# A change to a kernel

A Trainium2 kernel in raw Bass. Each change is traced through the code before it is run; then its result is given, and at the end why.

## The inputs

The reference program's inputs, by name, type and shape:

~~~text
dense_ctx: float32 [512, 16]
ids: int32 [512, 26]
tbl_0: float32 [12500, 32]
tbl_1: float32 [12500, 32]
tbl_2: float32 [1000, 32]
tbl_3: float32 [125000, 32]
tbl_4: float32 [12500, 32]
tbl_5: float32 [125000, 32]
tbl_6: float32 [1000, 32]
tbl_7: float32 [1000, 32]
tbl_8: float32 [12500, 32]
tbl_9: float32 [1000, 32]
tbl_10: float32 [1250, 32]
tbl_11: float32 [12500, 32]
tbl_12: float32 [125000, 32]
tbl_13: float32 [125000, 32]
tbl_14: float32 [1250, 32]
tbl_15: float32 [125000, 32]
tbl_16: float32 [1000, 32]
tbl_17: float32 [12500, 32]
tbl_18: float32 [1250, 32]
tbl_19: float32 [125000, 32]
tbl_20: float32 [12500, 32]
tbl_21: float32 [1250, 32]
tbl_22: float32 [125000, 32]
tbl_23: float32 [1250, 32]
tbl_24: float32 [1250, 32]
tbl_25: float32 [1250, 32]
W_top1: float32 [272, 512]
b_top1: float32 [512]
W_top2: float32 [512, 256]
b_top2: float32 [256]
W_top3: float32 [256, 1]
L0_rec_W1: float32 [128, 26, 26]
L0_rec_b1: float32 [128]
L0_rec_W2: float32 [128, 128, 26]
L0_rec_b2: float32 [128]
~~~

## The kernel

This version passes the check below.

~~~python
from contextlib import ExitStack
import concourse.bass as bass
from concourse import mybir
F32 = mybir.dt.float32
I32 = mybir.dt.int32
ALU = mybir.AluOpType
ACT = mybir.ActivationFunctionType
P = 128
EMB = 32
FIELDS = 26
HALF = FIELDS // 2
SHIFTS = HALF // 2 + 1
WRAP = SHIFTS - 1
HPAIR = HALF * SHIFTS
PAIRS = 2 * HPAIR + 1
C1 = PAIRS - P
C, D = (0, 5), (5, 6)
JLOW = 11
def inside(group, first):
    f0, size = group
    rows = []
    for d in range(size):
        rows.append((first, f0, d, size - d))
        first += size - d
    return rows
PC = inside(C, HPAIR)
PD = inside(D, PC[-1][0] + 1)
PONE = PD[-1][0] + 1
PCD = PONE + 1
PE_ = [PCD + C[1] * D[1], PCD + C[1] * D[1] + JLOW + 1]
assert PONE == P - 1 and PE_[1] + HALF == PAIRS
ONE = FIELDS
JW = FIELDS + 1
J1 = JW - JLOW
H = 128
BATCH = 512
TILES = BATCH // P
QUADS = 4
GROUPS = P // QUADS
GSTEP = 4
STEPS = GROUPS // GSTEP
NSTEP = GSTEP * QUADS
COL_A = P + 64
COL_B = COL_A + HALF
PCOLS = COL_B + HALF + WRAP
M1 = 64 + HALF
GRAM = J1 // 2
GSLOTS = 4
BANDS = [(64, 0, 4, 0), (96, 4, 4, 0), (0, 8, 3, 1), (32, 11, 2, 1)]
K1 = 96 + HALF
PARTS = [(0, 13, COL_A), (13, 20, COL_B), (20, 26, COL_B + 7)]
WARM = 24
D_CTX = 16
N_TOP1 = 512
N_TOP2 = 256
MT1 = N_TOP1 // P
MT2 = N_TOP2 // P
def dlrm_tower(nc, dense_ctx, ids, tables, W_top1, b_top1, W_top2, b_top2, W_top3, W1, b1, W2, b2, out):
    with ExitStack() as ctx:
        def sb(name, shape, dt=F32):
            return ctx.enter_context(nc.sbuf_tensor(name, shape, dt))
        def sem(name):
            return ctx.enter_context(nc.semaphore(name))
        w1 = sb("w1", [P, FIELDS, FIELDS])
        w2 = sb("w2", [P, H, FIELDS])
        wt1 = sb("wt1", [P, 2, N_TOP1])
        wt1c = sb("wt1c", [D_CTX, N_TOP1])
        wt2 = sb("wt2", [P, MT1, N_TOP2])
        vec = sb("vec", [10, P])
        dctx = sb("dctx", [P, TILES, D_CTX])
        ident = sb("ident", [P, P])
        ones = sb("ones", [P, P])
        vecT = sb("vecT", [P, 10])
        b2x32 = sb("b2x32", [P, 1])
        dctxT = sb("dctxT", [D_CTX, BATCH])
        w2t = sb("w2t", [P, FIELDS, H])
        w1ab = sb("w1ab", [P, HALF, HALF])
        w1s = sb("w1s", [P, PAIRS])
        ct = [sb(f"ct{s}", [P, HALF, HALF, HALF]) for s in range(2)]
        folded = sb("folded", [P, FIELDS, PAIRS])
        v0 = sb("v0", [P, FIELDS, H])
        v1 = sb("v1", [P, GRAM, H])
        w1sT0 = sb("w1sT0", [P, H])
        w1c = sb("w1c", [P, GSLOTS, H])
        idx = [sb(f"idx{i}", [P, FIELDS], I32) for i in range(2)]
        rows = sb("rows", [P, FIELDS, EMB])
        prod = sb("prod", [P, GROUPS, PCOLS])
        diag = sb("diag", [P, GROUPS, JW, QUADS])
        t0 = sb("t0", [P, JW, P])
        t1 = sb("t1", [P, GRAM + GSLOTS, P])
        z = [sb(f"z{i}", [P, P]) for i in range(2)]
        h1 = sb("h1", [P, MT1, P])
        h2 = sb("h2", [P, MT2, P])
        y = sb("y", [1, BATCH])
        bank = [ctx.enter_context(nc.psum_tensor(f"bank{i}", [P, 512], F32)) for i in range(8)]
        MOM = [(bank[0], bank[1]), (bank[2], bank[3])]
        Z1, Z2, L1, L2 = bank[4], bank[5], bank[6], bank[7]
        SETUP_BANKS = 6
        s_w1, s_w2, s_vec, s_ctx, s_wt = (sem(n) for n in ("s_w1", "s_w2", "s_vec", "s_ctx", "s_wt"))
        s_idx = [sem(f"s_idx{i}") for i in range(2)]
        s_got = [sem(f"s_got{i}") for i in range(3)]
        s_ident = sem("s_ident")
        s_pad = sem("s_pad")
        s_dv = sem("s_dv")
        s_w1s = sem("s_w1s")
        s_cross = sem("s_cross")
        s_su = sem("s_su")
        s_sf = sem("s_sf")
        s_turn = [sem(f"s_turn{i}") for i in range(3)]
        s_dup = sem("s_dup")
        s_diag = sem("s_diag")
        s_pa = sem("s_pa")
        s_pb = sem("s_pb")
        s_mom = sem("s_mom")
        s_e1 = sem("s_e1")
        s_e0 = sem("s_e0")
        s_eg = sem("s_eg")
        s_z = sem("s_z")
        s_zs = sem("s_zs")
        s_l1 = sem("s_l1")
        s_h1 = sem("s_h1")
        s_l2 = sem("s_l2")
        s_h2 = sem("s_h2")
        s_l3 = sem("s_l3")
        s_y = sem("s_y")
        s_out = sem("s_out")
        s_go = sem("s_go")
        setup = [("vec", 0, 1)]
        setup += [("w2t", j, min(4, FIELDS - j)) for j in range(0, FIELDS, 4)]
        setup += [("fold", j, 2) for j in range(0, FIELDS, 2)]
        setup += [("ctA", x, min(3, HALF - x)) for x in range(0, HALF, 3)]
        setup += [("ctB", x, min(3, HALF - x)) for x in range(0, HALF, 3)]
        setup += [("ctx", 0, TILES)]
        setup += [("wabT", b, n) for _, b, n, _ in BANDS]
        setup += [("w1sT", 0, 2)]
        setup += [("v0", j, min(4, FIELDS - j)) for j in range(HALF, FIELDS, 4)]
        setup += [("v1", x, min(4, J1 - 1 - x)) for x in range(0, J1 - 1, 4)]
        setup += [("v0", j, min(4, HALF - j)) for j in range(0, HALF, 4)]
        where = {}
        for q, (kind, first, n) in enumerate(setup):
            where[kind, first] = q + 1
        done = {kind: where[kind, first] for kind, first, n in setup}
        block = ctx.enter_context(nc.Block())
        @block.sync
        def _(sp):
            ids_v = ids.rearrange("(t p) f -> t p f", p=P)
            for i in range(2):
                sp.dma_start(idx[i][:], ids_v[i]).then_inc(s_idx[i], 16)
            sp.dma_start(w1[:], W1).then_inc(s_w1, 16)
            sp.dma_start(w2[:, 0:H // 2, :], W2[:, 0:H // 2, :]).then_inc(s_w2, 16)
            sp.dma_start(wt1[:], W_top1[0:2 * H, :].rearrange("(c p) n -> p c n", p=P)).then_inc(s_wt, 16)
            sp.dma_start(wt1c[:], W_top1[2 * H:2 * H + D_CTX, :]).then_inc(s_wt, 16)
            sp.dma_start(wt2[:], W_top2.rearrange("(c p) n -> p c n", p=P)).then_inc(s_wt, 16)
            for i in range(2):
                for part, (f0, f1, _) in enumerate(PARTS):
                    sp.wait_ge(s_got[part], 16 * (f1 - f0) * (i + 1))
                sp.dma_start(idx[i][:], ids_v[2 + i]).then_inc(s_idx[i], 16)
            sp.wait_ge(s_y, TILES)
            sp.dma_start(out.rearrange("(o b) c -> o (b c)", o=1), y[:]).then_inc(s_out, 16)
            sp.wait_ge(s_out, 16)
        @block.gpsimd
        def _(pool):
            nc.gpsimd.memset(ones[:], 1.0).then_inc(s_ident, 1)
            pool.wait_ge(s_ident, 1)
            nc.gpsimd.affine_select(out=ident[:], in_=ones[:], compare_op=ALU.is_equal, fill=0.0, base=0,
                                    pattern=[[-1, P]], channel_multiplier=1).then_inc(s_ident, 1)
            with nc.gpsimd.Fori(0, TILES // 2) as u:
                for i in range(2):
                    pool.wait_ge(s_idx[i], u * 16 + 16)
                    for part, (f0, f1, _) in enumerate(PARTS):
                        pool.wait_ge(s_turn[part], u * 2 + i + 1)
                        pool.sem_inc(s_go, 1)
                        for f in range(f0, f1):
                            pool.indirect_dma_start(
                                rows[:, f, :], None, tables[f],
                                bass.IndirectOffsetOnAxis(ap=idx[i][:, f:f + 1], axis=0)).then_inc(s_got[part], 16)
        @block.tensor
        def _(pe):
            pe.sem_inc(s_mom, STEPS)
            pe.sem_inc(s_z, 1)
            pe.wait_ge(s_ident, 2)
            for _ in range(WARM):
                nc.tensor.matmul(L2[:, 0:P], ident[:], ident[:], start=True, stop=True)
            for q, (kind, x0, n) in enumerate(setup):
                ps = bank[q % SETUP_BANKS]
                if q >= SETUP_BANKS:
                    pe.wait_ge(s_sf, q - SETUP_BANKS + 1)
                if kind == "vec":
                    pe.wait_ge(s_vec, 80)
                    mm = nc.tensor.transpose(ps[:, 0:10], vec[:], ident[0:10, 0:10])
                elif kind == "ctx":
                    pe.wait_ge(s_ctx, 16)
                    for i in range(n):
                        mm = nc.tensor.transpose(ps[0:D_CTX, i * P:(i + 1) * P], dctx[:, i, :], ident[:])
                elif kind == "w2t":
                    if x0 == 0:
                        pe.wait_ge(s_w2, 32)
                    for i in range(n):
                        mm = nc.tensor.transpose(ps[:, i * H:(i + 1) * H], w2[:, :, x0 + i], ident[:])
                elif kind == "fold":
                    if x0 == 0:
                        pe.wait_ge(s_w1s, 2)
                        pe.wait_ge(s_sf, done["w2t"])
                    for i in range(n):
                        mm = nc.tensor.matmul(ps[:, i * PAIRS:(i + 1) * PAIRS], w2t[:, x0 + i, :], w1s[:],
                                              start=True, stop=True)
                elif kind in ("ctA", "ctB"):
                    lo = 0 if kind == "ctA" else HALF
                    rhs = w1ab[:] if kind == "ctA" else w1ab[:].rearrange("h b a -> h a b")
                    for i in range(n):
                        mm = nc.tensor.matmul(ps[:, i * HALF * HALF:(i + 1) * HALF * HALF], w2t[:, lo + x0 + i, :], rhs,
                                              start=True, stop=True)
                elif kind == "wabT":
                    for i in range(n):
                        mm = nc.tensor.transpose(ps[0:HALF, i * H:(i + 1) * H], w1ab[:, x0 + i, :], ident[:])
                elif kind == "w1sT":
                    nc.tensor.transpose(ps[:, 0:H], w1s[:, 0:P], ident[:])
                    mm = nc.tensor.transpose(ps[0:C1, H:2 * H], w1s[:, P:PAIRS], ident[:])
                elif kind == "v0":
                    pe.wait_ge(s_cross, 2 if x0 >= HALF else 3)
                    for i in range(n):
                        mm = nc.tensor.transpose(ps[:, i * H:(i + 1) * H], folded[:, x0 + i, 0:P], ident[:])
                elif kind == "v1":
                    for i in range(n):
                        mm = nc.tensor.transpose(ps[0:C1, i * H:(i + 1) * H], folded[:, JLOW + x0 + i, P:PAIRS], ident[:])
                mm.then_inc(s_su, 1)
            pe.wait_ge(s_sf, len(setup))
            pe.wait_ge(s_pad, 1)
            pe.wait_ge(s_wt, 48)
            def moments(t):
                pe.wait_ge(s_diag, t * 12 + 12)
                pe.wait_ge(s_pa, t + 1)
                for s in range(STEPS):
                    m0, m1 = MOM[s % 2]
                    pe.wait_ge(s_pb, t * STEPS + s + 1)
                    if s >= 2:
                        pe.wait_ge(s_e0, t * STEPS + s - 1)
                        pe.wait_ge(s_eg, t * STEPS + s - 1)
                    for g in range(GSTEP):
                        G = s * GSTEP + g
                        mov = diag[:, G, :, :].rearrange("p j r -> p (j r)")
                        nc.tensor.matmul(m0[:, g * P:g * P + JW * QUADS], prod[:, G, 0:P], mov, start=True, stop=True)
                        mm = nc.tensor.matmul(m1[0:M1, g * J1 * QUADS:(g + 1) * J1 * QUADS], prod[:, G, P:P + M1],
                                              mov[:, JLOW * QUADS:], start=True, stop=True)
                    mm.then_inc(s_mom, 1)
            def z2_first(t):
                pe.wait_ge(s_e0, t * STEPS + STEPS)
                for j in range(FIELDS):
                    nc.tensor.matmul(Z2[:, 0:P], v0[:, j, :], t0[:, j, :], start=j == 0, stop=False)
            def z2_rest_z1(t):
                for x in range(GRAM):
                    k = slice(0, C1 if x == GRAM - 1 else 64 + C1)
                    nc.tensor.matmul(Z2[:, 0:P], v1[k, x, :], t1[k, x, :], start=False, stop=x == GRAM - 1)
                nc.tensor.matmul(Z1[:, 0:P], w1sT0[:], t0[:, ONE, :], start=True, stop=False)
                pe.wait_ge(s_eg, t * STEPS + STEPS)
                for x in range(GSLOTS):
                    mm = nc.tensor.matmul(Z1[:, 0:P], w1c[0:K1, x, :], t1[0:K1, GRAM + x, :], start=False,
                                          stop=x == GSLOTS - 1)
                mm.then_inc(s_z, 1)
            def mlp1(t):
                for m in range(MT1):
                    cols = slice(m * P, (m + 1) * P)
                    if m == 0:
                        pe.wait_ge(s_zs, t * 2 + 2)
                    nc.tensor.matmul(L1[:, cols], wt1c[:, cols], dctxT[:, bass.ds(t * P, P)], start=True, stop=False)
                    nc.tensor.matmul(L1[:, cols], wt1[:, 0, cols], z[0][:], start=False, stop=False)
                    mm = nc.tensor.matmul(L1[:, cols], wt1[:, 1, cols], z[1][:], start=False, stop=True)
                mm.then_inc(s_l1, 1)
            def mlp2(t):
                for m in range(MT2):
                    cols = slice(m * P, (m + 1) * P)
                    for c in range(MT1):
                        if m == 0:
                            pe.wait_ge(s_h1, t * MT1 + c + 1)
                        mm = nc.tensor.matmul(L2[:, cols], wt2[:, c, cols], h1[:, c, :], start=c == 0, stop=c == MT1 - 1)
                mm.then_inc(s_l2, 1)
            def mlp3(t):
                pe.wait_ge(s_h2, t * MT2 + MT2)
                for c in range(MT2):
                    mm = nc.tensor.matmul(L1[0:1, 0:P], vecT[:, 8 + c:9 + c], h2[:, c, :], start=c == 0, stop=c == MT2 - 1)
                mm.then_inc(s_l3, 1)
            moments(0)
            z2_first(0)
            z2_rest_z1(0)
            with nc.tensor.Fori(1, TILES) as t:
                moments(t)
                mlp1(t - 1)
                z2_first(t)
                mlp2(t - 1)
                z2_rest_z1(t)
                mlp3(t - 1)
            mlp1(TILES - 1)
            mlp2(TILES - 1)
            mlp3(TILES - 1)
        @block.scalar
        def _(act):
            act.dma_start(w2[:, H // 2:H, :], W2[:, H // 2:H, :]).then_inc(s_w2, 16)
            act.dma_start(vec[0:1, :], b1.rearrange("(o n) -> o n", o=1)).then_inc(s_vec, 16)
            act.dma_start(vec[1:2, :], b2.rearrange("(o n) -> o n", o=1)).then_inc(s_vec, 16)
            act.dma_start(vec[2:6, :], b_top1.rearrange("(o n) -> o n", n=P)).then_inc(s_vec, 16)
            act.dma_start(vec[6:8, :], b_top2.rearrange("(o n) -> o n", n=P)).then_inc(s_vec, 16)
            act.dma_start(vec[8:10, :], W_top3.rearrange("(o n) c -> o (n c)", n=P)).then_inc(s_vec, 16)
            act.dma_start(dctx[:], dense_ctx.rearrange("(t p) c -> p t c", p=P)).then_inc(s_ctx, 16)
            for q, (kind, x0, n) in enumerate(setup):
                ps = bank[q % SETUP_BANKS]
                act.wait_ge(s_su, q + 1)
                if kind == "vec":
                    ins = nc.scalar.copy(vecT[:], ps[:, 0:10])
                elif kind == "ctx":
                    ins = nc.scalar.copy(dctxT[:].rearrange("c (t g r) -> c t r g", t=TILES, r=QUADS),
                                         ps[0:D_CTX, 0:BATCH].rearrange("c (t r g) -> c t r g", t=TILES, r=QUADS))
                elif kind == "w2t":
                    ins = nc.scalar.copy(w2t[:, x0:x0 + n, :], ps[:, 0:n * H].rearrange("p (j h) -> p j h", h=H))
                elif kind == "fold":
                    ins = nc.scalar.copy(folded[:, x0:x0 + n, :],
                                         ps[:, 0:n * PAIRS].rearrange("p (j q) -> p j q", q=PAIRS))
                elif kind in ("ctA", "ctB"):
                    ins = nc.scalar.copy(ct[kind == "ctB"][:, x0:x0 + n, :, :].rearrange("p x b a -> p (x b a)"),
                                         ps[:, 0:n * HALF * HALF])
                elif kind == "wabT":
                    if x0 == 0:
                        act.wait_ge(s_pad, 1)
                    band, slot = next((band, slot) for band, b, _, slot in BANDS if b == x0)
                    ins = nc.scalar.copy(w1c[band:band + HALF, slot:slot + n, :],
                                         ps[0:HALF, 0:n * H].rearrange("p (j h) -> p j h", h=H))
                elif kind == "w1sT":
                    nc.scalar.copy(w1sT0[:], ps[:, 0:H])
                    ins = nc.scalar.copy(w1c[0:C1, 0, :], ps[0:C1, H:2 * H])
                elif kind == "v0":
                    ins = nc.scalar.copy(v0[:, x0:x0 + n, :], ps[:, 0:n * H].rearrange("p (j h) -> p j h", h=H))
                elif kind == "v1":
                    if x0 == 0:
                        act.wait_ge(s_pad, 1)
                    src = ps[0:C1, 0:n * H].rearrange("p (j h) -> p j h", h=H)
                    slot = x0 // 2
                    nc.scalar.copy(v1[0:C1, slot:slot + (n + 1) // 2, :], src[:, 0:n:2, :])
                    ins = nc.scalar.copy(v1[64:64 + C1, slot:slot + n // 2, :], src[:, 1:n:2, :])
                ins.then_inc(s_sf, 1)
            def fill_diag(t):
                act.wait_ge(s_mom, t * STEPS + STEPS)
                for part, (f0, f1, col) in enumerate(PARTS):
                    act.wait_ge(s_turn[part], t + 2)
                    for r in range(QUADS):
                        q = slice(32 * r, 32 * r + 32)
                        nc.scalar.copy(diag[q, :, f0:f1, r], prod[q, :, col:col + f1 - f0]).then_inc(s_diag, 1)
            def copy_moments(t):
                for s in range(STEPS):
                    m0, m1 = MOM[s % 2]
                    n = slice(s * NSTEP, (s + 1) * NSTEP)
                    act.wait_ge(s_mom, t * STEPS + STEPS + s + 1)
                    if s == 0:
                        act.wait_ge(s_z, t + 1)
                    def view(m, p, js, width):
                        return m[0:p, 0:GSTEP * width].rearrange("p (g j r) -> p j g r", g=GSTEP, r=QUADS)[:, js]
                    def dst(x, p0, p, js):
                        return x[p0:p0 + p, js, n].rearrange("p j (g r) -> p j g r", r=QUADS)
                    w = J1 * QUADS
                    nc.scalar.copy(dst(t1, 0, C1, slice(0, GRAM)), view(m1, C1, slice(0, J1, 2), w))
                    nc.scalar.copy(dst(t1, 64, C1, slice(0, GRAM - 1)), view(m1, C1, slice(1, J1 - 1, 2), w))
                    nc.scalar.copy(dst(t1, 0, C1, slice(GRAM, GRAM + 1)),
                                   view(m1, C1, slice(J1 - 1, J1), w)).then_inc(s_e1, 1)
                    nc.scalar.copy(dst(t0, 0, P, slice(0, JW)), view(m0, P, slice(0, JW), P)).then_inc(s_e0, 1)
            def copy_z(t):
                act.wait_ge(s_z, t + 2)
                nc.scalar.copy(z[0][:], Z1[:, 0:P]).then_inc(s_zs, 1)
                nc.scalar.activation(z[1][:], Z2[:, 0:P], ACT.Identity, bias=b2x32[:, 0:1]).then_inc(s_zs, 1)
            def relu1(t):
                act.wait_ge(s_l1, t + 1)
                for m in range(MT1):
                    nc.scalar.activation(h1[:, m, :], L1[:, m * P:(m + 1) * P], ACT.Relu,
                                         bias=vecT[:, 2 + m:3 + m]).then_inc(s_h1, 1)
            def relu2(t):
                act.wait_ge(s_l2, t + 1)
                for m in range(MT2):
                    nc.scalar.activation(h2[:, m, :], L2[:, m * P:(m + 1) * P], ACT.Relu,
                                         bias=vecT[:, 6 + m:7 + m]).then_inc(s_h2, 1)
            def copy_y(t):
                act.wait_ge(s_l3, t + 1)
                nc.scalar.copy(y[0:1, bass.ds(t * P, P)].rearrange("p (r g) -> p r g", r=QUADS),
                               L1[0:1, 0:P].rearrange("p (g r) -> p r g", r=QUADS)).then_inc(s_y, 1)
            fill_diag(0)
            copy_moments(0)
            fill_diag(1)
            copy_z(0)
            with nc.scalar.Fori(1, TILES - 1) as t:
                copy_moments(t)
                relu1(t - 1)
                fill_diag(t + 1)
                relu2(t - 1)
                copy_y(t - 1)
                copy_z(t)
            copy_moments(TILES - 1)
            relu1(TILES - 2)
            relu2(TILES - 2)
            copy_y(TILES - 2)
            copy_z(TILES - 1)
            relu1(TILES - 1)
            relu2(TILES - 1)
            copy_y(TILES - 1)
        @block.vector
        def _(dve):
            chain = [0]
            def link(ins):
                chain[0] += 1
                ins.then_inc(s_dv, 1)
            def linked():
                dve.wait_ge(s_dv, chain[0])
            for part in range(3):
                dve.sem_inc(s_turn[part], 1)
            dve.wait_ge(s_w1, 16)
            nc.vector.tensor_tensor(w1ab[:], w1[:, 0:HALF, HALF:FIELDS].rearrange("h a b -> h b a"),
                                    w1[:, HALF:FIELDS, 0:HALF], ALU.add).then_inc(s_w1s, 1)
            w1f = w1[:].rearrange("h i l -> h (i l)")
            step = FIELDS + 1
            def diagonal(i, l, n):
                a = i * FIELDS + l
                return w1f[:, a:a + (n - 1) * step + 1:step]
            for d in range(SHIFTS):
                c, k, o = d * HALF, HALF - d, HALF
                if d == 0:
                    nc.vector.tensor_copy(w1s[:, c:c + HALF], diagonal(o, o, HALF))
                    continue
                nc.vector.tensor_tensor(w1s[:, c:c + k], diagonal(o, o + d, k), diagonal(o + d, o, k), ALU.add)
                nc.vector.tensor_tensor(w1s[:, c + k:c + HALF], diagonal(o + k, o, d), diagonal(o, o + k, d), ALU.add)
            for c, o, d, n in PC + PD:
                if d == 0:
                    nc.vector.tensor_copy(w1s[:, c:c + n], diagonal(o, o, n))
                else:
                    nc.vector.tensor_tensor(w1s[:, c:c + n], diagonal(o, o + d, n), diagonal(o + d, o, n), ALU.add)
            nc.vector.tensor_tensor(w1s[:, PCD:PE_[0]].rearrange("h (c d) -> h c d", d=D[1]), w1[:, 0:D[0], D[0]:JLOW],
                                    w1[:, D[0]:JLOW, 0:D[0]].rearrange("h d c -> h c d"), ALU.add)
            for x, c in zip((JLOW, JLOW + 1), PE_):
                nc.vector.tensor_tensor(w1s[:, c:c + x], w1[:, x, 0:x], w1[:, 0:x, x], ALU.add)
                nc.vector.tensor_copy(w1s[:, c + x:c + x + 1], w1[:, x, x:x + 1])
            dve.wait_ge(s_sf, where["vec", 0])
            nc.vector.tensor_scalar(b2x32[:], vecT[:, 1:2], float(EMB), None, ALU.mult)
            nc.vector.tensor_copy(w1s[:, PONE:PONE + 1], vecT[:, 0:1]).then_inc(s_w1s, 1)
            link(nc.vector.memset(w1c[:], 0.0))
            link(nc.vector.memset(v1[32:64, :, :], 0.0))
            link(nc.vector.memset(prod[:, :, PAIRS:COL_A], 0.0))
            link(nc.vector.memset(prod[:, :, PONE], 1.0))
            link(nc.vector.memset(diag[:], 0.0))
            link(nc.vector.memset(t1[:, GRAM:GRAM + GSLOTS, :], 0.0))
            link(nc.vector.memset(t1[32:64, 0:GRAM, :], 0.0))
            linked()
            for r in range(QUADS):
                ins = nc.vector.memset(diag[32 * r:32 * r + 32, :, ONE, r], 1.0)
            ins.then_inc(s_pad, 1)
            def fields_in(t, part):
                f0, f1, col = PARTS[part]
                dve.wait_ge(s_got[part], (t + 1) * (16 * (f1 - f0)))
                nc.vector.transpose(prod[:, :, col:col + f1 - f0].rearrange("p g f -> p f g"),
                                    rows[:, f0:f1, :]).then_inc(s_turn[part], 1)
            def half_a(t):
                dve.wait_ge(s_mom, t * STEPS + STEPS)
                fields_in(t, 0)
                dve.wait_ge(s_turn[0], t + 2)
                products_a(nc.vector, prod).then_inc(s_pa, 1)
            def half_b(t):
                fields_in(t, 1)
                dve.wait_ge(s_turn[1], t + 2)
                nc.vector.tensor_copy(prod[:, :, COL_B + HALF:COL_B + HALF + WRAP],
                                      prod[:, :, COL_B:COL_B + WRAP]).then_inc(s_dup, 1)
                fields_in(t, 2)
            def steps(t):
                dve.wait_ge(s_turn[2], t + 2)
                dve.wait_ge(s_dup, t + 1)
                for s in range(STEPS + 2):
                    if s < STEPS:
                        products_b(nc.vector, prod, s * GSTEP, GSTEP).then_inc(s_pb, 1)
                    if s >= 2:
                        m1 = MOM[s % 2][1]
                        dve.wait_ge(s_mom, t * STEPS + STEPS + s - 1)
                        dve.wait_ge(s_e1, t * STEPS + s - 1)
                        if s == 2:
                            dve.wait_ge(s_z, t + 1)
                        n = slice((s - 2) * NSTEP, (s - 1) * NSTEP)
                        for p0, b, nb, slot in BANDS:
                            ins = nc.vector.tensor_copy(
                                t1[p0:p0 + HALF, GRAM + slot:GRAM + slot + nb, n].rearrange("p j (g r) -> p j g r", r=QUADS),
                                m1[64:64 + HALF, 0:GSTEP * J1 * QUADS].rearrange(
                                    "p (g j r) -> p j g r", g=GSTEP, r=QUADS)[:, HALF - JLOW + b:HALF - JLOW + b + nb])
                        ins.then_inc(s_eg, 1)
            def add_all(terms):
                for second in range(2):
                    for dest, *term in terms:
                        if term[second] is not None:
                            ins = nc.vector.tensor_tensor(dest, dest, term[second], ALU.add)
                    if not second:
                        link(ins)
                        linked()
                ins.then_inc(s_cross, 1)
            half_a(0)
            dve.wait_ge(s_sf, where["fold", HALF - 1])
            add_all(low_terms(folded))
            dve.wait_ge(s_sf, done["ctA"])
            add_all(cross_a(folded, ct[0]))
            half_b(0)
            dve.wait_ge(s_sf, done["ctB"])
            add_all(cross_b(folded, ct[1]))
            steps(0)
            with nc.vector.Fori(1, TILES) as t:
                half_a(t)
                half_b(t)
                steps(t)
def with_dims(ap, *dims):
    return bass.AP(tensor=ap.tensor, offset=ap.offset, ap=[list(ap.ap[0])] + [list(d) for d in dims])
def weight(folded, j, pair, *dims):
    return with_dims(folded[:, j, pair:pair + 1], *[(dj * PAIRS + dp, n) for dj, dp, n in dims])
def low_terms(folded):
    terms = []
    nd = D[1]
    for col, o, d, n in PC:
        terms.append((weight(folded, D[0], col, (1, 0, nd), (0, 1, n)),
                      weight(folded, o + d, PCD + o * nd, (0, 1, nd), (1, nd, n)),
                      weight(folded, o, PCD + (o + d) * nd, (0, 1, nd), (1, nd, n)) if d else None))
    for col, o, d, n in PD:
        terms.append((weight(folded, 0, col, (1, 0, C[1]), (0, 1, n)),
                      weight(folded, o + d, PCD, (0, nd, C[1]), (1, 1, n)),
                      weight(folded, o, PCD + d, (0, nd, C[1]), (1, 1, n)) if d else None))
    e_src = (0, PE_[1] - PE_[0], 2)
    e_dst = (1, 0, 2)
    for col, o, d, n in PC + PD:
        terms.append((weight(folded, JLOW, col, e_dst, (0, 1, n)),
                      weight(folded, o + d, PE_[0] + o, e_src, (1, 1, n)),
                      weight(folded, o, PE_[0] + o + d, e_src, (1, 1, n)) if d else None))
    terms.append((weight(folded, JLOW, PCD, e_dst, (0, nd, C[1]), (0, 1, nd)),
                  weight(folded, D[0], PE_[0], e_src, (0, 1, C[1]), (1, 0, nd)),
                  weight(folded, 0, PE_[0] + D[0], e_src, (1, 0, C[1]), (0, 1, nd))))
    terms.append((weight(folded, JLOW, PE_[0], e_dst, (0, 1, JLOW)),
                  weight(folded, 0, PE_[0] + JLOW, e_src, (1, 0, JLOW)), None))
    terms.append((weight(folded, JLOW + 1, PE_[1], (0, 1, JLOW)),
                  weight(folded, 0, PE_[1] + JLOW + 1, (1, 0, JLOW)), None))
    return terms
def crossed(ct, x, a, *dims):
    return with_dims(ct[:, x, 0, a:a + 1], (HALF, HALF), *[(dx * HALF * HALF + da, n) for dx, da, n in dims])
def cross_a(folded, ct):
    def dest(col, *dims):
        return weight(folded, HALF, col, (1, 0, HALF), *dims)
    terms = []
    for col, o, d, n in PC + PD:
        terms.append((dest(col, (0, 1, n)), crossed(ct, o + d, o, (1, 1, n)),
                      crossed(ct, o, o + d, (1, 1, n)) if d else None))
    terms.append((dest(PCD, (0, D[1], C[1]), (0, 1, D[1])),
                  crossed(ct, D[0], 0, (0, 1, C[1]), (1, 0, D[1])),
                  crossed(ct, 0, D[0], (1, 0, C[1]), (0, 1, D[1]))))
    for x, col in zip((JLOW, JLOW + 1), PE_):
        terms.append((dest(col, (0, 1, x + 1)), crossed(ct, x, 0, (0, 1, x + 1)), None))
        terms.append((dest(col, (0, 1, x)), None, crossed(ct, 0, x, (1, 0, x))))
    return terms
def cross_b(folded, ct):
    terms = []
    for d in range(SHIFTS):
        for i, n, up in ((0, HALF - d, d), (HALF - d, d, d - HALF)):
            if n:
                terms.append((weight(folded, 0, d * HALF + i, (1, 0, HALF), (0, 1, n)),
                              crossed(ct, i + up, i, (1, 1, n)), crossed(ct, i, i + up, (1, 1, n)) if d else None))
    return terms
def products_a(eng, prod):
    def field(f, n=1):
        return prod[:, :, COL_A + f:COL_A + f + n]
    for col, o, d, n in PC + PD:
        eng.tensor_tensor(prod[:, :, col:col + n], field(o, n), field(o + d, n), ALU.mult)
    start = field(0)
    eng.tensor_tensor(prod[:, :, PCD:PE_[0]].rearrange("p g (c d) -> p g c d", d=D[1]),
                      with_dims(start, (PCOLS, GROUPS), (1, C[1]), (0, D[1])),
                      with_dims(field(D[0]), (PCOLS, GROUPS), (0, C[1]), (1, D[1])), ALU.mult)
    for x, col in zip((JLOW, JLOW + 1), PE_):
        ins = eng.tensor_tensor(prod[:, :, col:col + x + 1], field(0, x + 1),
                                with_dims(field(x), (PCOLS, GROUPS), (0, x + 1)), ALU.mult)
    return ins
def products_b(eng, prod, g0, groups):
    dst = prod[:, g0:g0 + groups, 0:HPAIR].rearrange("p g (d i) -> p g d i", i=HALF)
    start = prod[:, g0:g0 + groups, COL_B:COL_B + HALF]
    left = with_dims(start, (PCOLS, groups), (0, SHIFTS), (1, HALF))
    right = with_dims(start, (PCOLS, groups), (1, SHIFTS), (1, HALF))
    return eng.tensor_tensor(dst, left, right, ALU.mult)
NAMES = (["dense_ctx", "ids"] + [f"tbl_{i}" for i in range(FIELDS)]
         + ["W_top1", "b_top1", "W_top2", "b_top2", "W_top3", "L0_rec_W1", "L0_rec_b1", "L0_rec_W2", "L0_rec_b2"])
def kernel(**inputs):
    import numpy as _np
    import concourse.bacc as _bacc
    from concourse import mybir as _mybir
    from concourse.bass_utils import run_bass_kernel_spmd as _run
    nc = _bacc.Bacc("TRN2", target_bir_lowering=False, num_devices=1)
    arrays, aps = {}, {}
    for name in NAMES:
        a = _np.ascontiguousarray(inputs[name])
        arrays[f"in_{name}_dram"] = a
        aps[name] = nc.dram_tensor(f"in_{name}_dram", a.shape, _mybir.dt.from_np(a.dtype), kind="ExternalInput").ap()
    out = nc.dram_tensor("out_0_dram", (BATCH, 1), _mybir.dt.float32, kind="ExternalOutput").ap()
    dlrm_tower(nc, aps["dense_ctx"], aps["ids"], [aps[f"tbl_{i}"] for i in range(FIELDS)],
               aps["W_top1"], aps["b_top1"], aps["W_top2"], aps["b_top2"], aps["W_top3"],
               aps["L0_rec_W1"], aps["L0_rec_b1"], aps["L0_rec_W2"], aps["L0_rec_b2"], out)
    r = _run(nc, [arrays], core_ids=[0])
    return r.results[0]["out_0_dram"]
~~~

## The check

Each version is built for the chip and then run in the instruction-level simulator with its race detector on. The run must end, and the outputs must be finite and agree with the reference within bounds. A version can fail by a data race, a semaphore race, a deadlock, NaN or inf, wrong values, a read of memory that it has not written, or a refusal by the build. The simulator fills memory that was never written with NaN and refuses most reads of bytes that still belong to an earlier tile.

## Change 1, to the kernel above

~~~diff
--- before.py
+++ after.py
@@ -48,7 +48,7 @@
 GSLOTS = 4
 BANDS = [(64, 0, 4, 0), (96, 4, 4, 0), (0, 8, 3, 1), (32, 11, 2, 1)]
 K1 = 96 + HALF
-PARTS = [(0, 13, COL_A), (13, 20, COL_B), (20, 26, COL_B + 7)]
+PARTS = [(0, 13, COL_A), (13, 23, COL_B), (23, 26, COL_B + 10)]
 WARM = 24
 D_CTX = 16
 N_TOP1 = 512
@@ -94,8 +94,10 @@
         y = sb("y", [1, BATCH])
         bank = [ctx.enter_context(nc.psum_tensor(f"bank{i}", [P, 512], F32)) for i in range(8)]
         MOM = [(bank[0], bank[1]), (bank[2], bank[3])]
-        Z1, Z2, L1, L2 = bank[4], bank[5], bank[6], bank[7]
-        SETUP_BANKS = 6
+        Z1, Z2 = bank[4], bank[5]
+        L1 = bank[0:4]
+        L2 = bank[6:8]
+        L3 = Z1
         s_w1, s_w2, s_vec, s_ctx, s_wt = (sem(n) for n in ("s_w1", "s_w2", "s_vec", "s_ctx", "s_wt"))
         s_idx = [sem(f"s_idx{i}") for i in range(2)]
         s_got = [sem(f"s_got{i}") for i in range(3)]
@@ -134,12 +136,18 @@
         setup += [("wabT", b, n) for _, b, n, _ in BANDS]
         setup += [("w1sT", 0, 2)]
         setup += [("v0", j, min(4, FIELDS - j)) for j in range(HALF, FIELDS, 4)]
+        before = len(setup)
         setup += [("v1", x, min(4, J1 - 1 - x)) for x in range(0, J1 - 1, 4)]
         setup += [("v0", j, min(4, HALF - j)) for j in range(0, HALF, 4)]
         where = {}
         for q, (kind, first, n) in enumerate(setup):
             where[kind, first] = q + 1
         done = {kind: where[kind, first] for kind, first, n in setup}
+        ring = where["w1sT", 0]
+        setup_bank = [q % 6 for q in range(ring)] + [4, 5, 6, 7] + [6 + q % 2 for q in range(len(setup) - before)]
+        assert len(setup_bank) == len(setup)
+        def freed(q):
+            return max([p + 1 for p in range(q) if setup_bank[p] == setup_bank[q]], default=0)
         block = ctx.enter_context(nc.Block())
         @block.sync
         def _(sp):
@@ -155,7 +163,7 @@
                 for part, (f0, f1, _) in enumerate(PARTS):
                     sp.wait_ge(s_got[part], 16 * (f1 - f0) * (i + 1))
                 sp.dma_start(idx[i][:], ids_v[2 + i]).then_inc(s_idx[i], 16)
-            sp.wait_ge(s_y, TILES)
+            sp.wait_ge(s_y, 1 + TILES)
             sp.dma_start(out.rearrange("(o b) c -> o (b c)", o=1), y[:]).then_inc(s_out, 16)
             sp.wait_ge(s_out, 16)
         @block.gpsimd
@@ -177,14 +185,16 @@
         @block.tensor
         def _(pe):
             pe.sem_inc(s_mom, STEPS)
-            pe.sem_inc(s_z, 1)
+            pe.sem_inc(s_z, 2)
+            pe.sem_inc(s_y, 1)
             pe.wait_ge(s_ident, 2)
             for _ in range(WARM):
-                nc.tensor.matmul(L2[:, 0:P], ident[:], ident[:], start=True, stop=True)
-            for q, (kind, x0, n) in enumerate(setup):
-                ps = bank[q % SETUP_BANKS]
-                if q >= SETUP_BANKS:
-                    pe.wait_ge(s_sf, q - SETUP_BANKS + 1)
+                nc.tensor.matmul(bank[7][:, 0:P], ident[:], ident[:], start=True, stop=True)
+            def make(q):
+                kind, x0, n = setup[q]
+                ps = bank[setup_bank[q]]
+                if freed(q):
+                    pe.wait_ge(s_sf, freed(q))
                 if kind == "vec":
                     pe.wait_ge(s_vec, 80)
                     mm = nc.tensor.transpose(ps[:, 0:10], vec[:], ident[0:10, 0:10])
@@ -217,16 +227,14 @@
                     nc.tensor.transpose(ps[:, 0:H], w1s[:, 0:P], ident[:])
                     mm = nc.tensor.transpose(ps[0:C1, H:2 * H], w1s[:, P:PAIRS], ident[:])
                 elif kind == "v0":
-                    pe.wait_ge(s_cross, 2 if x0 >= HALF else 3)
+                    if x0 in (0, HALF):
+                        pe.wait_ge(s_cross, 2 if x0 else 3)
                     for i in range(n):
                         mm = nc.tensor.transpose(ps[:, i * H:(i + 1) * H], folded[:, x0 + i, 0:P], ident[:])
                 elif kind == "v1":
                     for i in range(n):
                         mm = nc.tensor.transpose(ps[0:C1, i * H:(i + 1) * H], folded[:, JLOW + x0 + i, P:PAIRS], ident[:])
                 mm.then_inc(s_su, 1)
-            pe.wait_ge(s_sf, len(setup))
-            pe.wait_ge(s_pad, 1)
-            pe.wait_ge(s_wt, 48)
             def moments(t):
                 pe.wait_ge(s_diag, t * 12 + 12)
                 pe.wait_ge(s_pa, t + 1)
@@ -243,55 +251,71 @@
                         mm = nc.tensor.matmul(m1[0:M1, g * J1 * QUADS:(g + 1) * J1 * QUADS], prod[:, G, P:P + M1],
                                               mov[:, JLOW * QUADS:], start=True, stop=True)
                     mm.then_inc(s_mom, 1)
-            def z2_first(t):
+            def z2_b(t):
                 pe.wait_ge(s_e0, t * STEPS + STEPS)
-                for j in range(FIELDS):
-                    nc.tensor.matmul(Z2[:, 0:P], v0[:, j, :], t0[:, j, :], start=j == 0, stop=False)
-            def z2_rest_z1(t):
+                for j in range(HALF, FIELDS):
+                    nc.tensor.matmul(Z2[:, 0:P], v0[:, j, :], t0[:, j, :], start=j == HALF, stop=False)
+            def z2_second_chunk():
                 for x in range(GRAM):
                     k = slice(0, C1 if x == GRAM - 1 else 64 + C1)
-                    nc.tensor.matmul(Z2[:, 0:P], v1[k, x, :], t1[k, x, :], start=False, stop=x == GRAM - 1)
+                    nc.tensor.matmul(Z2[:, 0:P], v1[k, x, :], t1[k, x, :], start=False, stop=False)
+            def z1(t):
+                pe.wait_ge(s_y, t + 1)
                 nc.tensor.matmul(Z1[:, 0:P], w1sT0[:], t0[:, ONE, :], start=True, stop=False)
                 pe.wait_ge(s_eg, t * STEPS + STEPS)
                 for x in range(GSLOTS):
                     mm = nc.tensor.matmul(Z1[:, 0:P], w1c[0:K1, x, :], t1[0:K1, GRAM + x, :], start=False,
                                           stop=x == GSLOTS - 1)
                 mm.then_inc(s_z, 1)
-            def mlp1(t):
+            def z2_a():
+                for j in range(HALF):
+                    mm = nc.tensor.matmul(Z2[:, 0:P], v0[:, j, :], t0[:, j, :], start=False, stop=j == HALF - 1)
+                mm.then_inc(s_z, 1)
+            def mlp(t):
+                def chunk(m):
+                    return slice(m * P, (m + 1) * P)
                 for m in range(MT1):
-                    cols = slice(m * P, (m + 1) * P)
-                    if m == 0:
-                        pe.wait_ge(s_zs, t * 2 + 2)
-                    nc.tensor.matmul(L1[:, cols], wt1c[:, cols], dctxT[:, bass.ds(t * P, P)], start=True, stop=False)
-                    nc.tensor.matmul(L1[:, cols], wt1[:, 0, cols], z[0][:], start=False, stop=False)
-                    mm = nc.tensor.matmul(L1[:, cols], wt1[:, 1, cols], z[1][:], start=False, stop=True)
-                mm.then_inc(s_l1, 1)
-            def mlp2(t):
-                for m in range(MT2):
-                    cols = slice(m * P, (m + 1) * P)
-                    for c in range(MT1):
-                        if m == 0:
-                            pe.wait_ge(s_h1, t * MT1 + c + 1)
-                        mm = nc.tensor.matmul(L2[:, cols], wt2[:, c, cols], h1[:, c, :], start=c == 0, stop=c == MT1 - 1)
-                mm.then_inc(s_l2, 1)
-            def mlp3(t):
-                pe.wait_ge(s_h2, t * MT2 + MT2)
+                    nc.tensor.matmul(L1[m][:, 0:P], wt1c[:, chunk(m)], dctxT[:, bass.ds(t * P, P)], start=True, stop=False)
+                for c in range(2):
+                    pe.wait_ge(s_zs, t * 2 + c + 1)
+                    for m in range(MT1):
+                        mm = nc.tensor.matmul(L1[m][:, 0:P], wt1[:, c, chunk(m)], z[c][:], start=False, stop=c == 1)
+                        if c == 1:
+                            mm.then_inc(s_l1, 1)
+                for c in range(MT1):
+                    pe.wait_ge(s_h1, t * MT1 + c + 1)
+                    for m in range(MT2):
+                        mm = nc.tensor.matmul(L2[m][:, 0:P], wt2[:, c, chunk(m)], h1[:, c, :], start=c == 0,
+                                              stop=c == MT1 - 1)
+                        if c == MT1 - 1:
+                            mm.then_inc(s_l2, 1)
                 for c in range(MT2):
-                    mm = nc.tensor.matmul(L1[0:1, 0:P], vecT[:, 8 + c:9 + c], h2[:, c, :], start=c == 0, stop=c == MT2 - 1)
+                    pe.wait_ge(s_h2, t * MT2 + c + 1)
+                    mm = nc.tensor.matmul(L3[0:1, 0:P], vecT[:, 8 + c:9 + c], h2[:, c, :], start=c == 0, stop=c == MT2 - 1)
                 mm.then_inc(s_l3, 1)
+            for q in range(before):
+                make(q)
+            pe.wait_ge(s_sf, ring)
+            pe.wait_ge(s_pad, 1)
             moments(0)
-            z2_first(0)
-            z2_rest_z1(0)
+            for q in range(before, done["v1"]):
+                make(q)
+            z2_b(0)
+            z1(0)
+            for q in range(done["v1"], len(setup)):
+                make(q)
+            z2_second_chunk()
+            pe.wait_ge(s_sf, len(setup))
+            z2_a()
+            pe.wait_ge(s_wt, 48)
+            mlp(0)
             with nc.tensor.Fori(1, TILES) as t:
                 moments(t)
-                mlp1(t - 1)
-                z2_first(t)
-                mlp2(t - 1)
-                z2_rest_z1(t)
-                mlp3(t - 1)
-            mlp1(TILES - 1)
-            mlp2(TILES - 1)
-            mlp3(TILES - 1)
+                z2_b(t)
+                z1(t)
+                z2_second_chunk()
+                z2_a()
+                mlp(t)
         @block.scalar
         def _(act):
             act.dma_start(w2[:, H // 2:H, :], W2[:, H // 2:H, :]).then_inc(s_w2, 16)
@@ -301,8 +325,9 @@
             act.dma_start(vec[6:8, :], b_top2.rearrange("(o n) -> o n", n=P)).then_inc(s_vec, 16)
             act.dma_start(vec[8:10, :], W_top3.rearrange("(o n) c -> o (n c)", n=P)).then_inc(s_vec, 16)
             act.dma_start(dctx[:], dense_ctx.rearrange("(t p) c -> p t c", p=P)).then_inc(s_ctx, 16)
-            for q, (kind, x0, n) in enumerate(setup):
-                ps = bank[q % SETUP_BANKS]
+            def take(q):
+                kind, x0, n = setup[q]
+                ps = bank[setup_bank[q]]
                 act.wait_ge(s_su, q + 1)
                 if kind == "vec":
                     ins = nc.scalar.copy(vecT[:], ps[:, 0:10])
@@ -336,9 +361,10 @@
                     nc.scalar.copy(v1[0:C1, slot:slot + (n + 1) // 2, :], src[:, 0:n:2, :])
                     ins = nc.scalar.copy(v1[64:64 + C1, slot:slot + n // 2, :], src[:, 1:n:2, :])
                 ins.then_inc(s_sf, 1)
-            def fill_diag(t):
+            def fill_diag(t, parts):
                 act.wait_ge(s_mom, t * STEPS + STEPS)
-                for part, (f0, f1, col) in enumerate(PARTS):
+                for part in parts:
+                    f0, f1, col = PARTS[part]
                     act.wait_ge(s_turn[part], t + 2)
                     for r in range(QUADS):
                         q = slice(32 * r, 32 * r + 32)
@@ -349,7 +375,7 @@
                     n = slice(s * NSTEP, (s + 1) * NSTEP)
                     act.wait_ge(s_mom, t * STEPS + STEPS + s + 1)
                     if s == 0:
-                        act.wait_ge(s_z, t + 1)
+                        act.wait_ge(s_z, t * 2 + 2)
                     def view(m, p, js, width):
                         return m[0:p, 0:GSTEP * width].rearrange("p (g j r) -> p j g r", g=GSTEP, r=QUADS)[:, js]
                     def dst(x, p0, p, js):
@@ -360,43 +386,42 @@
                     nc.scalar.copy(dst(t1, 0, C1, slice(GRAM, GRAM + 1)),
                                    view(m1, C1, slice(J1 - 1, J1), w)).then_inc(s_e1, 1)
                     nc.scalar.copy(dst(t0, 0, P, slice(0, JW)), view(m0, P, slice(0, JW), P)).then_inc(s_e0, 1)
-            def copy_z(t):
-                act.wait_ge(s_z, t + 2)
+            def mlp(t):
+                act.wait_ge(s_z, t * 2 + 3)
                 nc.scalar.copy(z[0][:], Z1[:, 0:P]).then_inc(s_zs, 1)
+                act.wait_ge(s_z, t * 2 + 4)
                 nc.scalar.activation(z[1][:], Z2[:, 0:P], ACT.Identity, bias=b2x32[:, 0:1]).then_inc(s_zs, 1)
-            def relu1(t):
-                act.wait_ge(s_l1, t + 1)
                 for m in range(MT1):
-                    nc.scalar.activation(h1[:, m, :], L1[:, m * P:(m + 1) * P], ACT.Relu,
-                                         bias=vecT[:, 2 + m:3 + m]).then_inc(s_h1, 1)
-            def relu2(t):
-                act.wait_ge(s_l2, t + 1)
+                    act.wait_ge(s_l1, t * MT1 + m + 1)
+                    nc.scalar.activation(h1[:, m, :], L1[m][:, 0:P], ACT.Relu, bias=vecT[:, 2 + m:3 + m]).then_inc(s_h1, 1)
                 for m in range(MT2):
-                    nc.scalar.activation(h2[:, m, :], L2[:, m * P:(m + 1) * P], ACT.Relu,
-                                         bias=vecT[:, 6 + m:7 + m]).then_inc(s_h2, 1)
-            def copy_y(t):
+                    act.wait_ge(s_l2, t * MT2 + m + 1)
+                    nc.scalar.activation(h2[:, m, :], L2[m][:, 0:P], ACT.Relu, bias=vecT[:, 6 + m:7 + m]).then_inc(s_h2, 1)
                 act.wait_ge(s_l3, t + 1)
                 nc.scalar.copy(y[0:1, bass.ds(t * P, P)].rearrange("p (r g) -> p r g", r=QUADS),
-                               L1[0:1, 0:P].rearrange("p (g r) -> p r g", r=QUADS)).then_inc(s_y, 1)
-            fill_diag(0)
+                               L3[0:1, 0:P].rearrange("p (g r) -> p r g", r=QUADS)).then_inc(s_y, 1)
+            for q in range(done["fold"]):
+                take(q)
+            act.wait_ge(s_pad, 1)
+            fill_diag(0, [0])
+            for q in range(done["fold"], ring):
+                take(q)
+            fill_diag(0, [1, 2])
+            for q in range(ring, before):
+                take(q)
             copy_moments(0)
-            fill_diag(1)
-            copy_z(0)
+            for q in range(before, len(setup)):
+                take(q)
+            fill_diag(1, [0])
+            mlp(0)
             with nc.scalar.Fori(1, TILES - 1) as t:
+                fill_diag(t, [1, 2])
                 copy_moments(t)
-                relu1(t - 1)
-                fill_diag(t + 1)
-                relu2(t - 1)
-                copy_y(t - 1)
-                copy_z(t)
+                fill_diag(t + 1, [0])
+                mlp(t)
+            fill_diag(TILES - 1, [1, 2])
             copy_moments(TILES - 1)
-            relu1(TILES - 2)
-            relu2(TILES - 2)
-            copy_y(TILES - 2)
-            copy_z(TILES - 1)
-            relu1(TILES - 1)
-            relu2(TILES - 1)
-            copy_y(TILES - 1)
+            mlp(TILES - 1)
         @block.vector
         def _(dve):
             chain = [0]
@@ -462,18 +487,20 @@
                 nc.vector.tensor_copy(prod[:, :, COL_B + HALF:COL_B + HALF + WRAP],
                                       prod[:, :, COL_B:COL_B + WRAP]).then_inc(s_dup, 1)
                 fields_in(t, 2)
-            def steps(t):
+            def steps(t, between=()):
                 dve.wait_ge(s_turn[2], t + 2)
                 dve.wait_ge(s_dup, t + 1)
                 for s in range(STEPS + 2):
                     if s < STEPS:
                         products_b(nc.vector, prod, s * GSTEP, GSTEP).then_inc(s_pb, 1)
+                    if between and 2 <= s < STEPS:
+                        add(*between[s - 2])
                     if s >= 2:
                         m1 = MOM[s % 2][1]
                         dve.wait_ge(s_mom, t * STEPS + STEPS + s - 1)
                         dve.wait_ge(s_e1, t * STEPS + s - 1)
                         if s == 2:
-                            dve.wait_ge(s_z, t + 1)
+                            dve.wait_ge(s_z, t * 2 + 2)
                         n = slice((s - 2) * NSTEP, (s - 1) * NSTEP)
                         for p0, b, nb, slot in BANDS:
                             ins = nc.vector.tensor_copy(
@@ -481,24 +508,31 @@
                                 m1[64:64 + HALF, 0:GSTEP * J1 * QUADS].rearrange(
                                     "p (g j r) -> p j g r", g=GSTEP, r=QUADS)[:, HALF - JLOW + b:HALF - JLOW + b + nb])
                         ins.then_inc(s_eg, 1)
-            def add_all(terms):
-                for second in range(2):
-                    for dest, *term in terms:
-                        if term[second] is not None:
-                            ins = nc.vector.tensor_tensor(dest, dest, term[second], ALU.add)
-                    if not second:
-                        link(ins)
-                        linked()
-                ins.then_inc(s_cross, 1)
+            def add(terms, second, last):
+                if second:
+                    linked()
+                for dest, *term in terms:
+                    if term[second] is not None:
+                        ins = nc.vector.tensor_tensor(dest, dest, term[second], ALU.add)
+                if last:
+                    ins.then_inc(s_cross, 1)
+                else:
+                    link(ins)
             half_a(0)
             dve.wait_ge(s_sf, where["fold", HALF - 1])
-            add_all(low_terms(folded))
+            low = low_terms(folded)
+            add(low, 0, False)
+            add(low, 1, True)
             dve.wait_ge(s_sf, done["ctA"])
-            add_all(cross_a(folded, ct[0]))
+            cross = cross_a(folded, ct[0])
+            add(cross, 0, False)
+            add(cross, 1, True)
             half_b(0)
+            cross = cross_b(folded, ct[1])
             dve.wait_ge(s_sf, done["ctB"])
-            add_all(cross_b(folded, ct[1]))
-            steps(0)
+            third = -(-len(cross) // 3)
+            steps(0, [(cross[x * third:(x + 1) * third], second, second == 1 and x == 2)
+                      for second in range(2) for x in range(3)])
             with nc.vector.Fori(1, TILES) as t:
                 half_a(t)
                 half_b(t)
~~~

### Trace

1. Hunks in diff order.
- `PARTS` becomes 13, 10 and 3 fields, touching `s_got`, `s_turn` and the `prod` columns.
- Banks: `L1 = bank[0:4]` (also `MOM`), `L2 = bank[6:8]`, `L3 = Z1` (bank 4).
- `setup_bank` and `freed` replace the ring of six.
- SP waits `s_y` for `1 + TILES`.
- PE: `s_z` starts at 2 and `s_y` at 1; setup is split by `make`; Z2 is built as upper v0, v1, lower v0; a new `mlp(t)` runs in the same tile.
- ACT: `take`, `fill_diag(t, parts)`, one `mlp(t)`.
- DVE: `s_z` thresholds change; `cross_b` adds go inside `steps(0)`; `add_all` becomes `add`.

2. Fields. Part 1 is fields 13–22 at COL_B..COL_B+9, and part 2 is fields 23–25 at COL_B+10..+12. The wrap copy reads COL_B..COL_B+5, all inside part 1, which `s_turn[1]` covers. Every `s_got` threshold is computed from `f1 - f0` on SP, and on DVE too, and Pool issues the same count. Contiguous, no gap.

3. Setup list: 1 vec, 7 w2t, 13 fold, 5 ctA, 5 ctB, 1 ctx, 4 wabT, 1 w1sT gives `ring` = 37. Four upper v0 give `before` = 41. Then J1 = 16 gives four v1 (41–44) and four lower v0 (45–48), total 49. `setup_bank` has 37 + 4 + 8 = 49 entries, so the assert holds.
- q=37 on bank 4 waits for `s_sf` 35, and q=38 on bank 5 for 36.
- q=39 and 40 on banks 6 and 7 are first uses, after the PE's own warm matmuls on bank 7.
- q=41 waits for 40, q=42 for 41, q=43 for 42, q=45 for 44, q=46 for 45, q=48 for 47.
Each reuse waits for the ACT copy of the previous user.

4. Can the start deadlock? ACT takes 0–20, waits for `s_pad`, then `fill_diag(0,[0])` needs `s_mom` 8 (preset) and `s_turn[0]` 2. DVE reaches `s_pad` after only `s_sf` 1, and `half_a(0)` needs only gathers. DVE then needs `s_sf` 15, already possible. For ctA it needs 26; ACT takes 21–36 next, and PE makes those without `s_cross`. PE q=37 needs `s_cross` 2, which follows `cross_a`. `half_b(0)` then raises `s_turn[1]` and `s_turn[2]`, ACT raises `s_diag` to 12, takes 37–40 and enters `copy_moments(0)`. PE enters `moments(0)` after `s_sf` 37. There is no cycle.

5. After `moments(0)`: PE makes 41 and 42, and 43 waits for `s_sf` 42, which ACT gives after `copy_moments(0)`. `z2_b` waits for `s_e0` 8 and `z1` for `s_y` 1 (preset) and `s_eg` 8. DVE reaches `s_eg` 8 with no wait on 41–48. q=45 waits for `s_cross` 3, issued in `steps(0)` at s=7. ACT takes 41–48 before `fill_diag(1,[0])`. This runs through.

6. Is each v chunk present when used? `z2_b` reads v0[13..25], copied in takes 37–40, ahead of every `s_e0` increment on ACT's FIFO. `z2_second_chunk` comes after q=46, whose wait `s_sf` 45 covers take 44, the last v1. `z2_a` waits for 49. `w1c` and `w1sT0` are covered by 37, and the zero rows by `s_pad`. `wt1`, `wt1c` and `wt2` are covered by `s_wt` 48 before `mlp(0)`.

7. Interleaved adds. `cross_b` has 1 + 6·2 = 13 terms, `third` = 5, chunks of 5, 5 and 3. `between` has six entries, consumed at s=2..7. First-pass chunks run at s=2, 3, 4, each linked; at s=5 `linked()` waits for all three before the second pass reads those destinations. Only (second=1, x=2) is last, so `s_cross` becomes 3 after everything. Could v1 or upper v0 transposes meet these writes? `cross_b` writes j 0–12, pairs 0–90; v1 reads pairs 128–182, upper v0 reads j ≥ 13. Disjoint. Lower v0 waits for 3 at x0=0, and PE order carries 4, 8 and 12.

8. L1 shares banks 0–3 with moments. Can `mlp(t)` write over unread moments? `z2_b(t)` waited `s_e0` = 8t+8 and `z1(t)` `s_eg` = 8t+8, so ACT and DVE are finished. Can `moments(t+1)` collide with the Relu reads? PE waits `s_h1` through 4t+4 inside `mlp(t)`. While ACT reads L1[0], PE writes L1[1..3] in other banks. The four open groups have a bank each; the Trainium skill's PSUM page says a starting matmul clears bits over the whole bank, so separate banks matter here, and they are separate.

9. Bank 4: Z1 and L3. L3 is written after `s_h2`, later on ACT than the z[0] copy, and PE waited `s_zs`. `z1(t)` waits `s_y` ≥ t+1: for t=1 that is 2, the preset plus tile 0's y copy; for t=3 it is 4. Bank 5 is rewritten at t+1 after `s_zs` 2t+2. L2 waits `s_h2` 2t+2. Z2's group stays open while banks 4, 6 and 7 see starts, none of which is in bank 5.

10. Counts. `s_z`: preset 2; after tile 0, 3 (Z1) and 4 (Z2). ACT waits 2t+3 and 2t+4. `copy_moments(1)` and DVE's `steps(1)` wait 4, after the last reads of t0 and t1. At t=3 the wait is 8 = 2+6. `s_y` has two incrementers, PE's preset and ACT; ACT's first follows `s_l3`, after the preset in PE order, so PE's thresholds are met only by the intended copy. SP's 5 is the full total.

11. Reuse of SBUF. z is rewritten after ACT waited all `s_l1`; h1 after both `s_l2`; h2 after `s_l3`. The diag fill for t+1 part 0 waits `s_mom` 8(t+1)+8, after `moments(t)`. Tile t's `s_diag` sum is 12t+12 with 4 early and 8 late; the ACT loop covers t=1, 2 and the tail t=3. DVE overwrites `prod` only after `s_mom`, and `moments` itself waited for the diag copies.

12. Forecast: no access was left unordered and no wait unmet. The riskiest new access is L1 over the moment banks, closed by `pe.wait_ge(s_eg, t * STEPS + STEPS)` with `s_e0` before it, and by the `s_h1` waits on the way out. A pass is expected.

Verdict before the run: it passes the check (chance of passing: 88 in 100).

### Result

The version passed the check.

## Why change 1 passed

A near version failed with a data race:

~~~text
RaceCondition: Single-core race (core 0)
READ(folded) without proper synchronization with prior op WRITE(folded) which is DVE instruction #117, but this READ is only synchronized with DVE instructions through #116.
Prior Instruction I-1390 : DVE TensorTensor wait:S[s_dv]>=10 out=[dt.float32@folded_set+2475:[[4758, 128], [183, 13], [1, 4]]] in=[dt.float32@folded_set+2475:[[4758, 128], [183, 13], [1, 4]], dt.float32@ct0_set+1:[[2197, 128], [13, 13], [170, 4]]] op=AluOpType.add 
[cut]
~~~

From that version to this one:

~~~diff
--- before.py
+++ after.py
@@ -509,5 +509,5 @@
                                     "p (g j r) -> p j g r", g=GSTEP, r=QUADS)[:, HALF - JLOW + b:HALF - JLOW + b + nb])
                         ins.then_inc(s_eg, 1)
-            def add(terms, second):
+            def add(terms, second, last):
                 if second:
                     linked()
@@ -515,23 +515,23 @@
                     if term[second] is not None:
                         ins = nc.vector.tensor_tensor(dest, dest, term[second], ALU.add)
-                link(ins)
+                if last:
+                    ins.then_inc(s_cross, 1)
+                else:
+                    link(ins)
             half_a(0)
             dve.wait_ge(s_sf, where["fold", HALF - 1])
             low = low_terms(folded)
-            add(low, 0)
-            add(low, 1)
-            dve.sem_inc(s_cross, 1)
+            add(low, 0, False)
+            add(low, 1, True)
             dve.wait_ge(s_sf, done["ctA"])
             cross = cross_a(folded, ct[0])
-            add(cross, 0)
-            add(cross, 1)
-            dve.sem_inc(s_cross, 1)
+            add(cross, 0, False)
+            add(cross, 1, True)
             half_b(0)
             cross = cross_b(folded, ct[1])
             dve.wait_ge(s_sf, done["ctB"])
             third = -(-len(cross) // 3)
-            parts = [(cross[x * third:(x + 1) * third], second) for second in range(2) for x in range(3)]
-            steps(0, parts)
-            dve.sem_inc(s_cross, 1)
+            steps(0, [(cross[x * third:(x + 1) * third], second, second == 1 and x == 2)
+                      for second in range(2) for x in range(3)])
             with nc.vector.Fori(1, TILES) as t:
                 half_a(t)
~~~

The easiest thing to break is the handover of `folded` from DVE to PE. For those adds, PE's upper v0 transposes wait only on `s_cross`, so its count of 2 must mean that the adds of `low_terms` and `cross_a` have completed. Here `if last: ins.then_inc(s_cross, 1)` hangs the count on the final add of the second pass. The kernel before the change did the same, with `ins.then_inc(s_cross, 1)` ending `add_all`.

The near version instead ran `link(ins)` on that add and then `dve.sem_inc(s_cross, 1)`. The link raises `s_dv`, which PE never waits on, and the increment is not tied to the add. The Trainium skill's PSUM page states the rule: an increment carried by a sequencer-only instruction can fire while earlier work is in flight, so it belongs on the producing instruction.

The message fits. Offset 2475 is 13·183 + 96, so field 13, pair 96. The input `ct0_set+1` is the second term of `cross_a` for shift 1, and its `s_dv` wait of 10 counts 7 memsets, two `low` passes and the first cross pass. That wait covers DVE through #116. Instruction #117 opens the second pass and nothing covers it. The read is likely an upper v0 transpose; its line is cut.

The trace in hindsight. The forecast was right. Step 7 came nearest to deciding it: it followed `last` so that `s_cross` reaches 3 only with the final chunk, and it found the other reads of `folded` disjoint from `cross_b`. It did not ask whether the increment hangs on the add or stands alone, nor test count 2, which is where the near version failed. The run found none of the races or waits that step 12 still left as a forecast; it settles nothing about the chip.

To carry over. When a helper that ends a chain of DVE writes is split up, check that the semaphore the reader waits on is incremented by the last writing instruction itself, not by a separate `sem_inc` after it with no DVE wait for that instruction and no drain between.
